# A change to a kernel

A Trainium2 kernel in raw Bass. Each change is traced through the code before it is run; then its result is given, and at the end why.

## The inputs

The reference program's inputs, by name, type and shape:

~~~text
L0_attn_x: float32 [2, 1024, 128]
L0_attn_Wq: float32 [128, 128]
L0_attn_bq: float32 [128]
L0_attn_Wk: float32 [128, 128]
L0_attn_bk: float32 [128]
L0_attn_Wv: float32 [128, 128]
L0_attn_bv: float32 [128]
L0_attn_Wa: float32 [16, 128]
L0_attn_ba: float32 [16]
L0_attn_Wb: float32 [16, 128]
L0_attn_bb: float32 [16]
L0_attn_conv_q: float32 [128, 1, 4]
L0_attn_conv_k: float32 [128, 1, 4]
L0_attn_conv_v: float32 [128, 1, 4]
L0_attn_Wo: float32 [128, 128]
L0_attn_bo: float32 [128]
L0_ffn_w_gate: float32 [352, 128]
L0_ffn_w_up: float32 [352, 128]
L0_ffn_w_down: float32 [128, 352]
L1_attn_Wqkv: float32 [128, 384]
L1_attn_bqkv: float32 [384]
L1_attn_Wproj: float32 [128, 128]
L1_attn_bproj: float32 [128]
L1_ffn_gate_w: float32 [128, 8]
L1_ffn_sh_gate: float32 [128, 256]
L1_ffn_sh_up: float32 [128, 256]
L1_ffn_sh_down: float32 [256, 128]
L1_ffn_rt_gate: float32 [8, 128, 256]
L1_ffn_rt_up: float32 [8, 128, 256]
L1_ffn_rt_down: float32 [8, 256, 128]
~~~

## The kernel

This version passes the check below. Parts that the changes do not touch are left out, as marked.

~~~python
import concourse.bass as bass
from concourse import mybir
from contextlib import ExitStack
F32 = mybir.dt.float32
BF16 = mybir.dt.bfloat16
I32 = mybir.dt.int32
ALU = mybir.AluOpType
ACT = mybir.ActivationFunctionType
AX = mybir.AxisListType
BATCH, SEQ, D = 2, 1024, 128
TOKENS = BATCH * SEQ
P = 128
TILES = TOKENS // P
BANK = 512
LN_EPS = 1e-5
FF = 352
QBLOCK = 16
KT = [(0, 128), (128, 128), (256, FF - 256)]
EXPONENT_BITS = 0x7F800000
ONE_BELOW = 1.0 - 2.0 ** -24
# ... lines 21 to 23 left out
def wait(eng, sem, value):
    if not isinstance(value, int) or value > 0:
        eng.wait_ge(sem, value)
class Chain:
    def __init__(self, eng, sem):
        self.eng, self.sem, self.n = eng, sem, 0
    def mark(self, instruction):
        instruction.then_inc(self.sem, 1)
        self.n += 1
        return self.n
    def link(self, instruction):
        self.mark(instruction)
        self.eng.wait_ge(self.sem, self.n)
class Kernel:
    def __init__(self, nc, ctx):
        self.nc, self.ctx, self.stage = nc, ctx, 0
        self.x = self.sb("residual", [P, TILES, D])
        self.stats = self.sb("ln_stats", [P, TILES, 6])
        self.eps = self.sb("ln_eps", [P, 1])
        self.ident = self.sb("ident", [P, P])
        self.stage_sems = None
        self.s_ident = self.sem("s_ident")
    def ffn_weights(self, ctx):
        self.gu_wT = self.sb("gu_wT", [P, 2 * FF], ctx=ctx)
# ... lines 48 to 52 left out
    def sb(self, name, shape, dt=F32, ctx=None):
        return (ctx or self.ctx).enter_context(self.nc.sbuf_tensor(name, shape, dt))
    def ps(self, name, shape, dt=F32, ctx=None):
        return (ctx or self.ctx).enter_context(self.nc.psum_tensor(name, shape, dt))
    def sem(self, name):
        if self.stage_sems is None:
            return self.ctx.enter_context(self.nc.semaphore(name))
        self.stage_sems.append(self.nc.alloc_semaphore(name=name))
        return self.stage_sems[-1]
# ... lines 62 to 68 left out
def keep_busy(k, bank, count):
    for _ in range(count):
        k.nc.tensor.matmul(bank, k.ident[:, :], k.ident[:, :].unsqueeze(1).to_broadcast([P, BANK // P, P]), start=True, stop=True)
class Norm:
    def __init__(self, k, tag, ctx, xn=None):
        self.k, self.nc = k, k.nc
        self.stats = k.stats
        self.tmp = k.sb(f"ln_tmp{tag}", [P, 5, TILES], ctx=ctx)
        self.mean = k.sb(f"mean{tag}", [P, TILES], ctx=ctx)
        self.rstd = k.sb(f"rstd{tag}", [P, TILES], ctx=ctx)
        self.std = k.sb(f"std{tag}", [P, TILES], ctx=ctx)
        self.xn = xn if xn is not None else k.sb(f"xn{tag}", [P, TILES, D], ctx=ctx)
        self.s_var = k.sem(f"s_var{tag}")
        self.s_std = k.sem(f"s_std{tag}")
        self.s_rstd = k.sem(f"s_rstd{tag}")
        self.s_xn = k.sem(f"s_xn{tag}")
    def on_vector_stats(self, ch):
        nc, st, tmp = self.nc, self.stats, self.tmp
        ch.mark(nc.vector.tensor_tensor(tmp[:, 0, :], st[:, :, 1], st[:, :, 4], ALU.add))
        ch.mark(nc.vector.tensor_tensor(tmp[:, 1, :], st[:, :, 1], st[:, :, 4], ALU.subtract))
        ch.link(nc.vector.tensor_tensor(tmp[:, 2, :], st[:, :, 2], st[:, :, 5], ALU.add))
        ch.mark(nc.vector.tensor_scalar(self.mean[:, :], tmp[:, 0, :], 0.5, None, ALU.mult))
        ch.link(nc.vector.tensor_tensor(tmp[:, 3, :], tmp[:, 1, :], tmp[:, 1, :], ALU.mult))
        nc.vector.scalar_tensor_tensor(tmp[:, 4, :], tmp[:, 3, :], D / 4, tmp[:, 2, :], ALU.mult, ALU.add).then_inc(self.s_var, 1)
    def on_scalar(self, act):
        act.preload_act_table(ACT.Sqrt)
        act.wait_ge(self.s_var, 1)
        self.nc.scalar.activation(self.std[:, :], self.tmp[:, 4, :], ACT.Sqrt, bias=self.k.eps[:, 0:1], scale=1.0 / D).then_inc(self.s_std, 1)
    def on_vector_rstd(self, dve):
        dve.wait_ge(self.s_std, 1)
        self.nc.vector.reciprocal(self.rstd[:, :], self.std[:, :]).then_inc(self.s_rstd, 1)
    def on_vector_apply(self, dve, at=0, count=TILES):
        dve.wait_ge(self.s_rstd, 1)
        for t in range(at, at + count):
# ... lines 103 to 116 stand in the diff
        return ap.rearrange("p (b e) -> p b e", e=QBLOCK)
    def spread(self, ap):
# ... lines 119 to 147 stand in the diff
        self.k, self.nc, self.a, self.delta = k, k.nc, a, delta
        self.raw = k.sb("w_raw", [P, self.WIDTH], ctx=ctx)
        self.quantised = k.sb("w_quantised", [P, self.WIDTH], ctx=ctx)
        self.q = Quant(k, "w", self.WIDTH, ctx)
        self.turned = [gu[:, 0, 0], gu[:, 0, 1], gu[:, 1, 0]]
        (self.s_x, self.s_w, self.s_dve, self.s_y, self.s_round, self.s_wq, self.s_tp, self.s_ready) = (
            k.sem(n) for n in ("s_x", "s_w", "s_wdve", "s_wy", "s_wround", "s_wq", "s_wtp", "s_wready"))
    def on_sync(self, sp):
        raw, a = self.raw, self.a
        sp.dma_start(raw[:, 6 * D:], a["w_down"]).then_inc(self.s_w, 16)
        for m, w in enumerate((a["w_gate"], a["w_up"])):
            sp.dma_start(raw[:, (3 * m) * D:(3 * m + 2) * D].rearrange("p (t c) -> p t c", t=2),
                         w[0:2 * P, :].rearrange("(t p) c -> p t c", p=P)).then_inc(self.s_w, 16)
            sp.dma_start(raw[0:FF - 2 * P, (3 * m + 2) * D:(3 * m + 3) * D], w[2 * P:FF, :]).then_inc(self.s_w, 16)
# ... lines 162 to 164 left out
    def on_gpsimd(self, pool):
# ... lines 166 to 171 left out
        pool.wait_ge(self.s_y, 1)
        self.q.on_gpsimd_round(0).then_inc(self.s_round, 1)
        pool.wait_ge(self.s_round, 1)
        self.q.on_gpsimd_scale(self.quantised[:, :], 0).then_inc(self.s_wq, 1)
    def on_vector(self, dve):
        nc, ch = self.nc, Chain(dve, self.s_dve)
        for m in range(2):
            ins = nc.vector.memset(self.raw[FF - 2 * P:P, (3 * m + 2) * D:(3 * m + 3) * D], 0.0)
        ch.link(ins)
        self.delta.on_vector(dve)
        dve.wait_ge(self.s_w, 5 * 16)
        self.q.on_vector(ch, self.raw[:, :], 0, self.s_y)
        dve.wait_ge(self.s_x, 16)
# ... lines 185 to 193 left out
        ins.then_inc(self.s_tp, 1)
    def on_scalar(self, act):
        nc, k = self.nc, self.k
        act.wait_ge(self.s_tp, 1)
        for m in range(2):
            nc.scalar.copy(k.gu_wT[:, m * FF:(m + 1) * FF], self.turned[m][:, 0:FF])
        nc.scalar.activation(k.down_wT[:, 0:2, :].rearrange("p t c -> p (t c)"), self.turned[2][:, 0:2 * D], ACT.Identity, scale=0.5)
        nc.scalar.activation(k.down_wT[0:KT[2][1], 2, :], self.turned[2][0:KT[2][1], 2 * D:3 * D], ACT.Identity, scale=0.5
                             ).then_inc(self.s_ready, 1)
def fp4_ffn(k, tag, a, moe=None, delta=None, causal=None):
    nc = k.nc
    PAIRS = TILES // 2
# ... lines 206 to 231 stand in the diff
                def _(sp):
                    prepare.on_sync(sp)
            if moe:
                @block.sync
                def _(sp):
                    moe.on_sync(k, sp, a)
                    causal.on_sync(sp, a)
            @block.vector
            def _(dve):
                chx, chh = Chain(dve, s_xdve), Chain(dve, s_hdve)
# ... lines 242 to 254 stand in the diff
                if prepare:
                    nc.vector.memset(k.eps[:, :], LN_EPS)
                    own.link(k.tile_stats(0, TILES))
                ln.on_vector_stats(own)
                ln.on_vector_rstd(dve)
# ... lines 260 to 271 stand in the diff
                k.tile_stats(2 * (LAST - 1), 2)
                for n, s in enumerate((1, 0)):
                    dve.wait_ge(s_res, PAIRS + n)
                    k.tile_stats(2 * LAST + s, 1)
            @block.gpsimd
# ... lines 277 to 307 stand in the diff
                    pe.wait_ge(s_xq, g + 1)
                    wait(pe, s_hqT, evicted)
                    wait(pe, s_xqT, g - 1)
                    for t in range(XTILES):
                        ins = nc.tensor.transpose(tp[:, g % 2, t * P:(t + 1) * P], xq[:, g % 2, t * P:(t + 1) * P], k.ident[:, :])
                    ins.then_inc(s_xtp, 1)
                def gate_up(j):
                    pe.wait_ge(s_xqT, j // 2 + 1)
                    wait(pe, s_h, j)
# ... lines 317 to 324 stand in the diff
                    pe.wait_ge(s_hq, j + 1)
                    pe.wait_ge(s_xqT, XG if j > 1 else XG - 1)
                    wait(pe, s_hqT, j)
                    for s in range(2):
                        for t, (o, n) in enumerate(KT):
                            ins = nc.tensor.transpose(tp[0:n, s, t * P:(t + 1) * P], hq[:, s, o:o + n], k.ident[:, :])
# ... lines 331 to 338 stand in the diff
                    pe.wait_ge(s_hqT, j + 1)
                    for s in range(2):
                        for t, (o, n) in enumerate(KT):
                            ins = nc.tensor.matmul(y[:, j % 2, s * D:(s + 1) * D], hqT[0:n, s, t, :], k.down_wT[0:n, t, :],
                                                   start=False, stop=(t == len(KT) - 1), skip_group_check=True)
                    ins.then_inc(s_yd, 1)
                def turn_last(s):
                    if s == 1:
                        pe.wait_ge(s_hq1, 1)
                    else:
                        pe.wait_ge(s_hq, PAIRS)
                    wait(pe, s_hqT, LAST)
                    for t, (o, n) in enumerate(KT):
                        ins = nc.tensor.transpose(tp[0:n, s, t * P:(t + 1) * P], hq[:, s, o:o + n], k.ident[:, :])
                    ins.then_inc(s_tp, 1)
                def project_last(s):
                    pe.wait_ge(s_res, LAST - s)
                    nc.tensor.matmul(y[:, s, 0:D], k.ident[:, :], k.x[:, 2 * LAST + s, :], start=True, stop=False, skip_group_check=True)
                    pe.wait_ge(s_hqT, PAIRS + 1 - s)
                    for t, (o, n) in enumerate(KT):
                        ins = nc.tensor.matmul(y[:, s, 0:D], hqT[0:n, s, t, :], k.down_wT[0:n, t, :], start=False, stop=(t == len(KT) - 1),
                                               skip_group_check=True)
                    ins.then_inc(s_yd, 1)
                if prepare:
                    prepare.on_tensor(pe)
                else:
                    keep_busy(k, y[:, 0, :], 9)
                turn_x(0, 0)
                if prepare:
                    pe.wait_ge(prepare.s_ready, 1)
                    pe.wait_ge(prepare.s_x, 16)
                gate_up(0)
                turn_x(1, 0)
                turn_x(2, 0)
                gate_up(1)
                for j in range(PAIRS):
                    if j + 2 < PAIRS:
                        gate_up(j + 2)
                    else:
                        pe.wait_ge(s_h, PAIRS)
                        keep_busy(k, gu[:, 0, 0, :], 1)
                    if j == LAST:
                        turn_last(1)
                        turn_last(0)
                        project_last(1)
                        project_last(0)
                        keep_busy(k, gu[:, 0, 0, :], 1)
                        break
                    turn_h(j)
                    if j in XAFTER:
                        turn_x(XAFTER[j], j + 1)
                    residual(j)
                    project(j)
            @block.scalar
            def _(act):
                def columns(g):
                    act.wait_ge(s_xtp, g + 1)
                    nc.scalar.copy(xqT[:, g * XTILES * P:(g + 1) * XTILES * P], tp[:, g % 2, :]).then_inc(s_xqT, 1)
                def gate(j):
                    act.wait_ge(s_gu, j + 1)
                    wait(act, s_h, j)
                    nc.scalar.activation(silu[:, :, :], gu[:, :, 0, 0:FF], ACT.Silu).then_inc(s_silu, 1)
                def residual(j):
                    act.wait_ge(s_yd, j + 1)
                    nc.scalar.copy(k.x[:, 2 * j:2 * j + 2, :].rearrange("p t c -> p (t c)"), y[:, j % 2, 0:2 * D]).then_inc(s_res, 1)
                def hidden_columns(j):
                    act.wait_ge(s_tp, j + 1)
                    wait(act, s_yd, j)
                    nc.scalar.copy(hqT[:, :, 0:2, :].rearrange("p s t c -> p s (t c)"), tp[:, :, 0:2 * P])
                    nc.scalar.copy(hqT[0:KT[2][1], :, 2, :], tp[0:KT[2][1], :, 2 * P:3 * P]).then_inc(s_hqT, 1)
                if prepare:
                    delta.on_scalar(act)
                ln.on_scalar(act)
                act.preload_act_table(ACT.Silu)
                if prepare:
                    prepare.on_scalar(act)
                columns(0)
                gate(0)
                columns(1)
                columns(2)
                gate(1)
                for j in range(LAST):
                    if j + 2 < PAIRS:
                        gate(j + 2)
                    hidden_columns(j)
                    if j in XAFTER:
                        columns(XAFTER[j])
                    if j >= 1:
                        residual(j - 1)
                residual(LAST - 1)
                for n, s in enumerate((1, 0)):
                    act.wait_ge(s_tp, PAIRS + n)
                    nc.scalar.copy(hqT[:, s, 0:2, :].rearrange("p s c -> p (s c)"), tp[:, s, 0:2 * P])
                    nc.scalar.copy(hqT[0:KT[2][1], s, 2, :], tp[0:KT[2][1], s, 2 * P:3 * P]).then_inc(s_hqT, 1)
                for n, s in enumerate((1, 0)):
                    act.wait_ge(s_yd, PAIRS + n)
                    nc.scalar.copy(k.x[:, 2 * LAST + s, :], y[:, s, 0:D]).then_inc(s_res, 1)
HEADS = 16
DH = D // HEADS
TAPS = 4
CHUNK = 32
CHUNKS = SEQ // CHUNK
NC = BATCH * CHUNKS
PAIRS = CHUNK // 2
NORM_EPS = 1e-6
class Delta:
    def __init__(self, k, ctx):
        self.k, self.nc = k, k.nc
        self.same_head = k.sb("same_head", [P, P], ctx=ctx)
        self.channel = k.sb("channel", [P, DH], ctx=ctx)
        self.ones = k.sb("ones", [P, 1], ctx=ctx)
        self.pick = k.sb("pick", [P, DH, P], ctx=ctx)
        self.place = k.sb("place", [P, DH, P], ctx=ctx)
        self.wT = k.sb("d_wT", [P, 3, P], ctx=ctx)
        self.gT = k.sb("d_gT", [P, 2, HEADS], ctx=ctx)
        self.bias = k.sb("d_bias", [P, 5], ctx=ctx)
        self.taps = k.sb("d_taps", [P, 3, TAPS], ctx=ctx)
        self.woT = k.sb("d_woT", [P, P], ctx=ctx)
        self.bo = k.sb("d_bo", [P, P], ctx=ctx)
        self.q_norm = k.sb("d_q_norm", [P, 2, TILES], ctx=ctx)
        self.q_scale = k.sb("d_q_scale", [P, TILES], ctx=ctx)
        self.s_mask, self.s_maskv, self.s_w = k.sem("s_mask"), k.sem("s_maskv"), k.sem("s_dw")
        self.LOADS = 15
    def on_sync(self, sp, w):
# ... lines 463 to 470 left out
        sp.dma_start(self.bo[:, :], w["bo"].to_broadcast([P, P])).then_inc(self.s_w, 16)
# ... lines 472 to 483 left out
    def on_vector(self, dve):
        nc, k = self.nc, self.k
        dve.wait_ge(k.s_ident, 2)
        nc.vector.tensor_reduce(self.channel[:, :], k.ident[:, :].rearrange("p (h e) -> p e h", e=DH), AX.X,
                                ALU.add).then_inc(self.s_maskv, 1)
    def on_scalar(self, act):
# ... lines 490 to 492 left out
        for e in range(DH):
            nc.scalar.activation(self.pick[:, e, :], self.same_head[:, :], ACT.Identity, scale=self.channel[:, e:e + 1])
# ... lines 495 to 524 left out
def delta_front(k, delta, kT, decay, nab, bv, qpad, qdiag, xnT):
# ... lines 526 to 535 left out
    with ExitStack() as ctx:
        ln = Norm(k, "_d", ctx)
# ... lines 538 to 552 left out
        (s_ldve, s_tp, s_xT, s_pad, s_sel, s_g, s_diag, s_pj, s_used, s_dve, s_cvk, s_key, s_sqk, s_cvv, s_cvlast, s_value, s_ss, s_rt,
         s_inv, s_back, s_fin) = (k.sem(n) for n in (
             "s_dldve", "s_dtp", "s_dxT", "s_dpad", "s_sel", "s_dg", "s_diag", "s_dpj", "s_used", "s_ddve", "s_cvk", "s_dkey",
             "s_sqk", "s_cvv", "s_cvlast", "s_value", "s_ss", "s_rt", "s_inv", "s_back", "s_dfin"))
        with nc.Block() as block:
            @block.gpsimd
            def _(pool):
# ... lines 560 to 564 left out
                pool.wait_ge(ln.s_xn, TILES)
                for m in range(2):
                    nc.gpsimd.tensor_copy(gwide[:, m, :].rearrange("p (h d) -> p h d", d=DH),
                                          delta.gT[:, m, :].unsqueeze(2).to_broadcast([P, HEADS, DH])).then_inc(s_g, 1)
            @block.tensor
            def _(pe):
                def turn(g):
                    wait(pe, s_xT, g - 1)
                    for t in range(GROUP * g, GROUP * (g + 1)):
                        pe.wait_ge(ln.s_xn, t + 1)
                        ins = nc.tensor.transpose(tp[:, g % 2, (t % GROUP) * P:(t % GROUP + 1) * P], ln.xn[:, t, :], k.ident[:, :])
                    ins.then_inc(s_tp, 1)
                def project(n):
                    m, c = PROJECTED[n]
                    wait(pe, s_xT, c + 1)
                    wait(pe, s_used, n - 3)
# ... lines 581 to 600 left out
                def key_factors(c):
                    pe.wait_ge(s_inv, 1)
                    wait(pe, s_fin, c - 1)
                    for s in range(GROUP * c, GROUP * (c + 1)):
                        ins = nc.tensor.matmul(tp[:, c % 2, (s % GROUP) * P:(s % GROUP + 1) * P],
                                               k.ident[0:TILES, s:s + 1].to_broadcast([TILES, P]), norm[:, 2, :], start=True, stop=True)
# ... lines 607 to 633 left out
            def _(act):
                def columns(g):
                    act.wait_ge(s_tp, g + 1)
                    nc.scalar.copy(xnT[:, g * BANK:(g + 1) * BANK], tp[:, g % 2, :]).then_inc(s_xT, 1)
# ... lines 638 to 643 left out
                def key(b):
                    at = slice(b * SEQ, (b + 1) * SEQ)
# ... lines 646 to 655 left out
                ln.on_scalar(act)
                act.preload_act_table(ACT.Silu)
                for j in range(TAPS):
                    nc.scalar.activation(diag[:, j, :], k.ident[:, :], ACT.Identity, scale=delta.taps[:, V, j:j + 1]).then_inc(s_diag, 1)
                for j in range(TAPS):
                    nc.scalar.activation(qdiag[:, j, :], k.ident[:, :], ACT.Identity, scale=delta.taps[:, Q, j:j + 1])
                act.wait_ge(s_pad, 2)
                columns(0)
                columns(1)
                projected(0)
                columns(2)
                projected(1)
                columns(3)
# ... lines 669 to 686 left out
            def _(dve):
                ch = Chain(dve, s_dve)
                def taps(m, b, dst, done):
                    dve.wait_ge(s_used, (0, 0, NB)[m] + PER_SEQ * (b + 1))
                    for j in range(TAPS):
                        src, by = pad[m][:, b, j:SEQ + j], delta.taps[:, m, j:j + 1]
                        if j == 0:
                            ins = nc.vector.tensor_scalar(dst, src, by, None, ALU.mult)
                        else:
                            ins = nc.vector.scalar_tensor_tensor(dst, src, by, dst, ALU.mult, ALU.add)
# ... lines 697 to 706 left out
                dve.wait_ge(ln.s_xn, TILES)
# ... lines 708 to 715 left out
                nc.vector.reciprocal(norm[:, 2, :], norm[:, 1, :]).then_inc(s_inv, 1)
# ... lines 717 to 741 left out
def delta_scan(k, delta, hist, qT, kT, decay, nab, bv, s1, qpad, qdiag, xnT):
# ... lines 743 to 749 left out
    with ExitStack() as ctx:
# ... lines 751 to 759 left out
        s_made, s_taken, s_square, s_qsum, s_qroot, s_qn = (
            k.sem(n) for n in ("s_query_made", "s_query_taken", "s_square", "s_qsum", "s_qroot", "s_qn"))
# ... lines 762 to 766 left out
        s_init, s_key, s_kk, s_cross, s_ga, s_aa, s_ub = (
            k.sem(n) for n in ("s_init", "s_key", "s_kk", "s_cross", "s_ga", "s_aa", "s_ub"))
        s_prod, s_sum, s_u, s_y, s_w, s_o1, s_o2, s_dec, s_added, s_state, s_kept = (
            [k.sem(f"{n}{kind}") for kind in range(2)]
# ... lines 771 to 775 left out
        def halves(ap):
# ... lines 777 to 779 left out
        def spread(ap):
            return ap.unsqueeze(1).to_broadcast([P, DH, NC])
        with nc.Block() as block:
            @block.gpsimd
            def _(pool):
                def factors(p):
                    nc.gpsimd.tensor_tensor(aa[:, p, :], decay[:, 2 * p, :], decay[:, 2 * p + 1, :], ALU.mult).then_inc(s_aa, 1)
                def decays(kind, p):
                    wait(pool, s_state[kind], p)
                    pool.wait_ge(s_aa, p + 1)
                    nc.gpsimd.tensor_tensor(decayed[:, kind], before(kind, p), spread(aa[:, p, :]), ALU.mult).then_inc(s_dec[kind], 1)
                def add_first(kind, p):
                    pool.wait_ge(s_dec[kind], p + 1)
                    pool.wait_ge(s_o1[kind], p + 1)
                    nc.gpsimd.tensor_tensor(decayed[:, kind], decayed[:, kind], outer1[:, kind], ALU.add).then_inc(s_added[kind], 1)
                nc.gpsimd.memset(start[:, OWN], 0.0).then_inc(s_init, 1)
                nc.gpsimd.tensor_copy(start[:, THROUGH], delta.channel[:, :].unsqueeze(2).to_broadcast([P, DH, NC])).then_inc(s_init, 1)
                def join_own(p):
                    pool.wait_ge(s_added[OWN], p + 1)
                    pool.wait_ge(s_o2[OWN], p + 1)
                    nc.gpsimd.tensor_tensor(hist[:, OWN, p], decayed[:, OWN], outer2_own[:, :, :], ALU.add).then_inc(s_state[OWN], 1)
# ... lines 801 to 840 left out
            def _(pe):
# ... lines 842 to 847 left out
                def add_rows(kind, p):
                    pe.wait_ge(s_prod[kind], p + 1)
                    wait(pe, s_kept[kind], p)
# ... lines 851 to 854 left out
                def query_project(c, half):
                    wait(pe, s_taken, c)
# ... lines 857 to 859 left out
                def query_conv(c, n):
                    half, j = n // TAPS, n % TAPS
# ... lines 862 to 912 left out
            def _(dve):
                def product(kind, p):
                    dve.wait_ge(s_key, p + 1)
                    wait(dve, s_state[kind], p)
# ... lines 917 to 919 left out
                def weights(kind, p):
                    two = slice(2 * p, 2 * p + 2)
                    dve.wait_ge(s_sum[kind], p + 1)
                    u = sums[:, kind, 1]
                    nc.vector.tensor_tensor(u, sums[:, kind, 0], nab[:, two, :], ALU.mult).then_inc(s_u[kind], 1)
                    dve.wait_ge(s_u[kind], p + 1)
                    if kind == OWN:
                        u = sums[:, kind, 2]
                        nc.vector.tensor_tensor(u, sums[:, kind, 1], bv[:, two, :], ALU.add).then_inc(s_ub, 1)
                        dve.wait_ge(s_ub, p + 1)
                    nc.vector.tensor_tensor(wt[:, kind, 0:2, :], u[:, 0, :].unsqueeze(1).to_broadcast([P, 2, NC]), ga[:, p],
                                            ALU.mult).then_inc(s_y[kind], 1)
                    dve.wait_ge(s_y[kind], p + 1)
                    nc.vector.tensor_tensor(wt[:, kind, 2, :], u[:, 1, :], wt[:, kind, 0, :], ALU.add).then_inc(s_w[kind], 1)
                def outers(kind, p):
# ... lines 935 to 938 left out
                    wait(dve, s_state[kind], p)
                    nc.vector.tensor_tensor(halves(second), halves(spread(wt[:, kind, 2, :])), key(p, 1),
                                            ALU.mult).then_inc(s_o2[kind], 1)
                def join_through(p):
                    dve.wait_ge(s_o2[THROUGH], p + 1)
                    dve.wait_ge(s_added[THROUGH], p + 1)
                    nc.vector.tensor_tensor(hist[:, THROUGH, p], decayed[:, THROUGH], outer2[:, THROUGH], ALU.add).then_inc(s_state[THROUGH], 1)
# ... lines 946 to 967 left out
                nc.vector.tensor_scalar(delta.q_norm[:, 1, :], delta.q_norm[:, 0, :], NORM_EPS, None, ALU.add).then_inc(s_qn, 1)
                dve.wait_ge(s_qn, 1)
                nc.vector.reciprocal(delta.q_scale[:, :], delta.q_norm[:, 1, :])
def delta_starts(k, delta, hist, first, qT, qa, decay, s1, qw, z, zT, za, zw, spare):
    nc = k.nc
    LAST = PAIRS - 1
# ... lines 974 to 977 left out
    with ExitStack() as ctx:
# ... lines 979 to 982 left out
        S = k.sb("S", [P, 2, BATCH, P], ctx=ctx)
        psR = k.ps("psR", [P, 2, BANK // P, P], ctx=ctx)
        psS = k.ps("psS", [P, 2, BANK // P, P], ctx=ctx)
        s_qa = k.sem("s_qa")
        s_ends, s_fin, s_chain, s_R, s_T, s_S, s_z, s_cleared, s_early = (
            k.sem(n) for n in ("s_ends", "s_fin2", "s_chain", "s_R", "s_T", "s_S", "s_z", "s_first_cleared", "s_early"))
        by_chunk = hist[:, :, LAST].rearrange("p k e (b n) -> p k b n e", b=BATCH)
        with nc.Block() as block:
# ... lines 991 to 1039 left out
            def _(dve):
                def weigh_own(n):
# ... lines 1042 to 1045 left out
                    to, by = (state, qT[:, 2 * p + 1, :]) if second else (first[:, p + 1], qa[:, p + 1, :])
                    nc.vector.tensor_tensor(to, state, by.unsqueeze(1).to_broadcast([P, DH, NC]), ALU.mult)
                for c in range(CHUNKS - 1):
# ... lines 1049 to 1053 left out
                    nc.vector.tensor_tensor(R[:, (c + 1) % 2], psR[:, c % 2, 0:BATCH],
                                            delta.same_head[:, :].unsqueeze(1).to_broadcast([P, BATCH, P]), ALU.mult).then_inc(s_R, 1)
# ... lines 1056 to 1059 left out
            def _(act):
                def spread(c):
                    if c >= RING:
                        act.wait_ge(s_chain, c - RING + 1)
                    if c >= DIRECT:
                        act.wait_ge(s_ends, 2)
                        nc.scalar.copy(fin[:, c % RING].rearrange("p k b (h e) -> p (k b) h e", e=DH),
                                       ends[:, c].rearrange("p k b e -> p (k b) e").unsqueeze(2).to_broadcast([P, 2 * BATCH, HEADS, DH])
                                       ).then_inc(s_fin, 1)
                    else:
                        for kind in range(2):
                            nc.scalar.copy(fin[:, c % RING, kind].rearrange("p b (h e) -> p b h e", e=DH),
                                           by_chunk[:, kind, :, c, :].unsqueeze(2).to_broadcast([P, BATCH, HEADS, DH])).then_inc(s_fin, 1)
# ... lines 1073 to 1085 left out
    at = slice(c * BANK // CHUNK, (c + 1) * BANK // CHUNK)
    return (zT[:, :, at].rearrange("p t n -> p n t"), z[:, c * BANK:(c + 1) * BANK].rearrange("p (n t) -> p n t", t=CHUNK))
def z_scaled(pool, k, zT, za, zw, decay, w1, c):
    at = slice(c * BANK // CHUNK, (c + 1) * BANK // CHUNK)
# ... lines 1090 to 1094 left out
def delta_out(k, delta, hist, first, z, kT, decay, w1, qw, zT, za, zw, oT, spare):
# ... lines 1096 to 1099 left out
    LAST = PAIRS - 1
# ... lines 1101 to 1103 left out
    with ExitStack() as ctx:
        ps = k.ps("out_ps", [P, NB, 2, PAIRS, PERB], ctx=ctx)
        through = k.sb("through", [P, 2, LAST, DH, PERB], ctx=ctx)
        extra = spare[:, 0:8, :].rearrange("p t n -> p (t n)").rearrange("p (a q n) -> p a q n", a=2, q=PAIRS)
        s_joined = k.sem("s_joined")
        s_res, s_z, s_za, s_first, s_weighed, s_ready, s_dots, s_extra, s_o, s_copied, s_y = (
            k.sem(n) for n in ("s_dres", "s_zcopied", "s_za", "s_first", "s_weighed", "s_ready", "s_dots", "s_extra", "s_o", "s_ocopied", "s_y"))
        oT = oT[:, :, :].rearrange("p t n -> p (t n)")
        def spread(ap, n):
            return ap.unsqueeze(2).to_broadcast([P, n, DH, PERB])
        def columns(c):
            return slice(c * PERB, (c + 1) * PERB)
        with nc.Block() as block:
# ... lines 1117 to 1123 left out
            def _(pe):
# ... lines 1125 to 1130 left out
                def dots(c):
                    to = z[:, c * BANK:c * BANK + BANK // 2]
                    nc.tensor.matmul(to, delta.same_head[:, :], qw[:, :, columns(c)], start=True, stop=False)
                    nc.tensor.matmul(to, delta.same_head[:, :], zw[:, :, columns(c)], start=False, stop=True).then_inc(s_dots, 1)
# ... lines 1135 to 1138 left out
                def project(n):
# ... lines 1140 to 1143 left out
                    ins.then_inc(s_y, 1)
# ... lines 1145 to 1167 left out
            def _(dve):
                for n, c in enumerate(ORDER):
# ... lines 1170 to 1173 left out
                    if n >= 2:
                        wait(dve, s_o, n - 1)
                    nc.vector.tensor_tensor(through[:, n % 2], late[:, 0:LAST], spread(za[:, 1:, at], LAST), ALU.mult).then_inc(s_first, 1)
                    dve.wait_ge(s_first, 2 * n + 1)
                    nc.vector.tensor_tensor(first[:, 1:, :, at], first[:, 1:, :, at], through[:, n % 2], ALU.add).then_inc(s_joined, 1)
                    nc.vector.tensor_tensor(late, late, spread(by_pair(zT[:, :, :])[:, :, 1, at], PAIRS), ALU.mult).then_inc(s_weighed, 1)
                    if n >= 1:
                        dve.wait_ge(s_weighed, n + 1)
                        nc.vector.tensor_tensor(hist[:, 0, :, :, at], hist[:, 0, :, :, at], late, ALU.add).then_inc(s_ready, 1)
# ... lines 1183 to 1186 left out
                    nc.vector.tensor_tensor(extra[:, n % 2, 0], extra[:, n % 2, 0], za[:, 0, at], ALU.add).then_inc(s_extra, 1)
                for n, c in enumerate(ORDER):
                    dve.wait_ge(s_y, n + 1)
# ... lines 1190 to 1192 left out
                    ins.then_inc(s_res, 1)
                    dve.wait_ge(s_res, n + 1)
# ... lines 1195 to 1205 left out
INNER = 256
HALVES = INNER // P
class Moe:
    def __init__(self, k, ctx):
        self.router = k.sb("m_router", [P, EXPERTS], ctx=ctx)
        self.shared_gu = k.sb("m_shared_gu", [P, 2, INNER], ctx=ctx)
        self.shared_down = k.sb("m_shared_down", [P, HALVES, D], ctx=ctx)
        self.gu = k.sb("m_gu", [P, EXPERTS, 2 * INNER], ctx=ctx)
        self.down = k.sb("m_down", [P, EXPERTS, HALVES * D], ctx=ctx)
        self.not_yet = k.sb("m_not_yet", [P, P], ctx=ctx)
        self.going = k.sb("m_going", [P, EXPERTS, TILES], ctx=ctx)
        self.ones = k.sb("m_ones", [P, P], ctx=ctx)
        self.falling = k.sb("m_falling", [P, EXPERTS], ctx=ctx)
        self.full = k.sb("m_full", [P, TILES], ctx=ctx)
        self.slot = k.sb("m_slot", [P, SLOTS], ctx=ctx)
        self.edge = k.sb("m_edge", [P, SLOTS], ctx=ctx)
        self.lane = k.sb("m_lane", [P, P], ctx=ctx)
        self.spare = k.sb("m_spare", [P, SLOTS], ctx=ctx)
        self.next = k.sb("m_next", [P, 1], ctx=ctx)
        self.s_w, self.s_c = k.sem("s_mw"), k.sem("s_mc")
        self.LOADS = 7
    def on_sync(self, k, sp, w):
# ... lines 1228 to 1231 left out
        for m, name in enumerate(("rt_gate", "rt_up")):
            sp.dma_start(self.gu[:, :, m * INNER:(m + 1) * INNER], w[name].rearrange("e p i -> p e i")).then_inc(self.s_w, 16)
# ... lines 1234 to 1250 left out
def moe_ffn(k, moe, rows_dram, result_dram, tag, out=None):
# ... lines 1252 to 1255 left out
    with ExitStack() as ctx:
        f = lambda name, shape, dt=F32: k.sb(f"{name}{tag}", shape, dt, ctx=ctx)
        ln = Norm(k, tag, ctx)
        xnT = f("xnT", [P, TOKENS])
        xs = f("xs", [P, TILES, D])
# ... lines 1261 to 1275 left out
        rowsT, silu, h, hT = f("rowsT", [P, 2, P]), f("r_silu", [P, 2, INNER]), f("r_h", [P, 2, INNER]), f("r_hT", [P, 2, INNER])
        back = f("back", [P, TILES, D])
        bank = k.ps(f"m_bank{tag}", [P, 8, BANK], ctx=ctx)
# ... lines 1279 to 1281 left out
        gu, tph, y, tpx = bank[:, 0:2, :], bank[:, 2:4, :], bank[:, 4:6, :], bank[:, 6:8, :]
        names = ("s_ndve", "s_ntp", "s_xnT", "s_lg", "s_top", "s_score", "s_hot", "s_cnt", "s_rdve", "s_xs", "s_kept", "s_slot", "s_number", "s_lane",
                 "s_found", "s_filled", "s_source", "s_target", "s_which", "s_sgu", "s_ssilu", "s_sh", "s_sy", "s_sres")
        (s_ndve, s_tp, s_xnT, s_lg, s_top, s_score, s_hot, s_cnt, s_dve, s_xs, s_kept, s_slot, s_number, s_lane, s_found, s_filled, s_source,
         s_target, s_which, s_sgu, s_ssilu, s_sh, s_sy, s_sres) = (k.sem(f"{n}{tag}") for n in names)
        names = ("s_added", "s_tx", "s_xT", "s_rgu", "s_rsilu", "s_rh", "s_th", "s_hT", "s_ry", "s_rres", "s_stored", "s_out")
        s_added, s_tx, s_xT, s_gu, s_silu, s_h, s_th, s_hT, s_y, s_res, s_stored, s_out = (k.sem(f"{n}{tag}") for n in names)
        s_rows = [k.sem(f"s_rows{j}{tag}") for j in range(SLOTS)]
        s_back = [k.sem(f"s_back{n}{tag}") for n in range(4)]
# ... lines 1291 to 1295 left out
        with nc.Block() as block:
            @block.sync
            def _(sp):
                for g in range(NB):
                    sp.wait_ge(s_xs, GROUP * (g + 1))
                    sp.dma_start(tiled(rows_dram)[:, GROUP * g:GROUP * (g + 1), :], xs[:, GROUP * g:GROUP * (g + 1), :]).then_inc(s_kept, 16)
# ... lines 1302 to 1311 left out
            def _(pool):
# ... lines 1313 to 1321 left out
                for j in range(SLOTS):
                    pool.wait_ge(s_res, j + 1)
# ... lines 1324 to 1327 left out
            def _(pe):
                def turn(g):
                    for t in range(GROUP * g, GROUP * (g + 1)):
                        pe.wait_ge(ln.s_xn, t + 1)
# ... lines 1332 to 1445 left out
            def _(act):
                def columns(j):
                    act.wait_ge(s_tx, j + 1)
                    if j >= 2:
                        act.wait_ge(s_gu, j - 1)
                    nc.scalar.copy(rowsT[:, j % 2, :], tpx[:, j % 2, 0:P]).then_inc(s_xT, 1)
# ... lines 1452 to 1600 left out
HALFQ = QT // 2
# ... lines 1602 to 1610 left out
BLOCKS = [x for p in range(HALFQ) for x in runs_of(p) + runs_of(QT - 1 - p)]
NST, NMX = len(ITEMS), len(BLOCKS) // HALFQ
# ... lines 1613 to 1622 left out
    at, out = 0, []
# ... lines 1624 to 1662 left out
class CausalWeights:
    LOADS = 6
    def __init__(self, k, ctx):
        self.qkv = k.sb("c_wqkv", [P, 3 * D], ctx=ctx)
        self.proj = k.sb("c_wp", [P, D], ctx=ctx)
        self.bias = k.sb("c_bias", [P, 2], ctx=ctx)
        self.wide = k.sb("c_wide", [P, 2, D], ctx=ctx)
        self.s_w = k.sem("s_cw")
# ... lines 1671 to 1677 left out
def causal_attention(k, weights, parts_dram, tag="_c"):
# ... lines 1679 to 1683 left out
    with ExitStack() as ctx:
# ... lines 1685 to 1708 left out
        YT = k.sb("YT", [P, BATCH, SEQ], ctx=ctx)
        den = k.sb("c_den", [P, 2 * P], ctx=ctx)
        rec = k.sb("c_rec", [P, 2 * P], ctx=ctx)
        bank = k.ps("c_bank", [P, 8, BANK], ctx=ctx)
        ln = Norm(k, tag, ctx)
# ... lines 1714 to 1749 left out
        def output_of(eng, h, g):
            par, b = divmod(g, BATCH)
            dst = YT[h * DH:(h + 1) * DH, b, :].rearrange("p (n two c) -> p two n c", two=2, c=P)[:, par]
            eng.dma_start(dst, OT[32 * g:32 * g + DH, h % 2, :].rearrange("p (n c) -> p n c", c=P)).then_inc(s_yt[h % 2], 16)
            eng.dma_start(den[h * DH + 2 * g:h * DH + 2 * g + 2, :], OT[32 * g + DH:32 * g + DH + 1, h % 2, :]).then_inc(s_yt[h % 2], 16)
        with nc.Block() as block:
# ... lines 1756 to 1926 left out
            def _(act):
                def columns(c):
                    act.wait_ge(s_t, c + 1)
                    nc.scalar.copy(xnT[:, c * BANK:(c + 1) * BANK], bank[:, c, :]).then_inc(s_xT, 1)
# ... lines 1931 to 1973 left out
            def _(pe):
# ... lines 1975 to 2005 left out
                def max_item(m):
                    h, blocks = m // NMX, BLOCKS[HALFQ * (m % NMX):HALFQ * (m % NMX + 1)]
# ... lines 2008 to 2146 left out
~~~

## The check

Each version is built for the chip and then run in the instruction-level simulator with its race detector on. The run must end, and the outputs must be finite and agree with the reference within bounds. A version can fail by a data race, a semaphore race, a deadlock, NaN or inf, wrong values, a read of memory that it has not written, or a refusal by the build. The simulator fills memory that was never written with NaN and refuses most reads of bytes that still belong to an earlier tile.

## Change 1, to the kernel above

~~~diff
--- before.py
+++ after.py
@@ -103,14 +103,12 @@
             self.nc.vector.tensor_scalar(self.xn[:, t, :], self.k.x[:, t, :], self.mean[:, t:t + 1],
                                          self.rstd[:, t:t + 1], ALU.subtract, ALU.mult).then_inc(self.s_xn, 1)
 class Quant:
-    LINKS = 6
-    SCALED = 4
-    def __init__(self, k, tag, width, ctx, spare=None):
+    def __init__(self, k, tag, width, ctx, ahead=1):
         self.nc, self.w, self.nb = k.nc, width, width // QBLOCK
-        small = spare if spare is not None else k.sb(f"q_small{tag}", [P, 2 * self.nb], ctx=ctx)[:, :]
-        self.amax, self.inv = small[:, 0:self.nb], small[:, self.nb:2 * self.nb]
-        self.scale = k.sb(f"q_scale{tag}", [P, 2, self.nb], ctx=ctx)
-        self.xs = k.sb(f"q_xs{tag}", [P, width], ctx=ctx)
+        self.amax = k.sb(f"q_amax{tag}", [P, self.nb], ctx=ctx)
+        self.inv = k.sb(f"q_inv{tag}", [P, ahead, self.nb], ctx=ctx)
+        self.scale = k.sb(f"q_scale{tag}", [P, 3, self.nb], ctx=ctx)
+        self.xs = k.sb(f"q_xs{tag}", [P, ahead, width], ctx=ctx)
         self.magic = k.sb(f"q_magic{tag}", [P, 2, width], ctx=ctx)
         self.y = k.sb(f"q_y{tag}", [P, 2, width], ctx=ctx)
     def blocks(self, ap):
@@ -119,29 +117,36 @@
         return ap.unsqueeze(2).to_broadcast([P, self.nb, QBLOCK])
     def half(self, s):
         return slice(s * self.w // 2, (s + 1) * self.w // 2)
-    def on_vector(self, ch, src, slot, s_y, halves=False):
-        nc, xs, magic = self.nc, self.xs[:, :], self.magic[:, slot, :]
-        ch.link(nc.vector.tensor_reduce(self.amax, self.blocks(src), AX.X, ALU.max, apply_absolute_value=True))
-        ch.link(nc.vector.tensor_scalar(self.scale[:, slot, :], self.amax, 1.0 / 6.0, 1e-12, ALU.mult, ALU.max))
-        ch.link(nc.vector.reciprocal(self.inv, self.scale[:, slot, :]))
-        ch.link(nc.vector.tensor_tensor(self.blocks(xs), self.blocks(src), self.spread(self.inv), ALU.mult))
+    def inverse(self, ch, src, n, at=0):
+        nc = self.nc
+        ch.link(nc.vector.tensor_reduce(self.amax[:, :], self.blocks(src), AX.X, ALU.max, apply_absolute_value=True))
+        ch.link(nc.vector.tensor_scalar(self.scale[:, n % 3, :], self.amax[:, :], 1.0 / 6.0, 1e-12, ALU.mult, ALU.max))
+        return nc.vector.reciprocal(self.inv[:, at, :], self.scale[:, n % 3, :])
+    def divide(self, eng, src, at=0):
+        return eng.tensor_tensor(self.blocks(self.xs[:, at, :]), self.blocks(src), self.spread(self.inv[:, at, :]), ALU.mult)
+    def lifted(self, ch, n, s_y, halves=False, at=0):
+        nc, xs, magic, y = self.nc, self.xs[:, at, :], self.magic[:, n % 2, :], self.y[:, n % 2, :]
         ch.link(nc.vector.tensor_scalar(magic.bitcast(I32), xs.bitcast(I32), EXPONENT_BITS, None, ALU.bitwise_and))
         ch.link(nc.vector.tensor_scalar(magic, magic, 1.0, GRID_MAGIC, ALU.max, ALU.mult))
         if not halves:
-            nc.vector.scalar_tensor_tensor(self.y[:, slot, :], xs, ONE_BELOW, magic, ALU.mult, ALU.add).then_inc(s_y, 1)
+            nc.vector.scalar_tensor_tensor(y, xs, ONE_BELOW, magic, ALU.mult, ALU.add).then_inc(s_y, 1)
             return
-        at = [self.half(s) for s in range(2)]
-        nc.vector.scalar_tensor_tensor(self.y[:, slot, at[0]], xs[:, at[0]], ONE_BELOW, magic[:, at[0]], ALU.mult, ALU.add).then_inc(s_y, 1)
-        ch.link(nc.vector.scalar_tensor_tensor(self.y[:, slot, at[1]], xs[:, at[1]], ONE_BELOW, magic[:, at[1]], ALU.mult, ALU.add))
-        ch.link(nc.vector.tensor_tensor(self.y[:, slot, at[1]], self.y[:, slot, at[1]], magic[:, at[1]], ALU.subtract))
-    def on_gpsimd_round(self, slot, at=slice(None)):
-        return self.nc.gpsimd.tensor_tensor(self.y[:, slot, at], self.y[:, slot, at], self.magic[:, slot, at], ALU.subtract)
-    def on_gpsimd_scale(self, dst, slot):
-        return self.nc.gpsimd.tensor_tensor(self.blocks(dst), self.blocks(self.y[:, slot, :]),
-                                            self.spread(self.scale[:, slot, :]), ALU.mult)
-    def scale_half(self, eng, dst, slot, s):
-        by = self.scale[:, slot, s * self.nb // 2:(s + 1) * self.nb // 2].unsqueeze(2).to_broadcast([P, self.nb // 2, QBLOCK])
-        return eng.tensor_tensor(self.blocks(dst), self.blocks(self.y[:, slot, self.half(s)]), by, ALU.mult)
+        one, two = (self.half(s) for s in range(2))
+        nc.vector.scalar_tensor_tensor(y[:, one], xs[:, one], ONE_BELOW, magic[:, one], ALU.mult, ALU.add).then_inc(s_y, 1)
+        ch.link(nc.vector.scalar_tensor_tensor(y[:, two], xs[:, two], ONE_BELOW, magic[:, two], ALU.mult, ALU.add))
+        ch.link(nc.vector.tensor_tensor(y[:, two], y[:, two], magic[:, two], ALU.subtract))
+    def on_vector(self, ch, src, n, s_y):
+        ch.link(self.inverse(ch, src, n))
+        ch.link(self.divide(self.nc.vector, src))
+        self.lifted(ch, n, s_y)
+    def on_gpsimd_round(self, n, at=slice(None)):
+        return self.nc.gpsimd.tensor_tensor(self.y[:, n % 2, at], self.y[:, n % 2, at], self.magic[:, n % 2, at], ALU.subtract)
+    def on_gpsimd_scale(self, dst, n):
+        return self.nc.gpsimd.tensor_tensor(self.blocks(dst), self.blocks(self.y[:, n % 2, :]),
+                                            self.spread(self.scale[:, n % 3, :]), ALU.mult)
+    def scale_half(self, eng, dst, n, s):
+        by = self.scale[:, n % 3, s * self.nb // 2:(s + 1) * self.nb // 2].unsqueeze(2).to_broadcast([P, self.nb // 2, QBLOCK])
+        return eng.tensor_tensor(self.blocks(dst), self.blocks(self.y[:, n % 2, self.half(s)]), by, ALU.mult)
 class Prepare:
     WIDTH = 6 * D + FF
     def __init__(self, k, a, delta, gu, ctx):
@@ -206,26 +211,27 @@
     LAST = PAIRS - 1
     XG = 4
     XTILES = TILES // XG
-    XAFTER = {1: 3}
+    XAFTER = {0: XG - 1}
     with ExitStack() as ctx:
         W2 = 2 * FF
         ln = Norm(k, tag, ctx)
         xqT = k.sb(f"xqT{tag}", [P, TOKENS], ctx=ctx)
         xq = k.sb(f"xq{tag}", [P, 2, XTILES * D], ctx=ctx)
         silu = k.sb(f"silu{tag}", [P, 2, FF], ctx=ctx)
-        h = k.sb(f"h{tag}", [P, 2, FF], ctx=ctx)
+        h = k.sb(f"h{tag}", [P, 2, 2, FF], ctx=ctx)
         hq = k.sb(f"hq{tag}", [P, 2, FF], ctx=ctx)
         hqT = k.sb(f"hqT{tag}", [P, 2, len(KT), P], ctx=ctx)
         gu = k.ps(f"gu{tag}", [P, 2, 2, BANK], ctx=ctx)
         prepare = Prepare(k, a, delta, gu, ctx) if delta else None
         tp = k.ps(f"htp{tag}", [P, 2, BANK], ctx=ctx)
         y = k.ps(f"y{tag}", [P, 2, BANK], ctx=ctx)
-        qx = Quant(k, f"x{tag}", XTILES * D, ctx, y[:, 1, 2 * D:2 * D + 2 * XTILES * D // QBLOCK])
-        qh = Quant(k, f"h{tag}", W2, ctx, gu[:, 1, 1, FF:FF + 2 * W2 // QBLOCK])
+        qx = Quant(k, f"x{tag}", XTILES * D, ctx)
+        qh = Quant(k, f"h{tag}", W2, ctx, ahead=2)
+        pair = lambda j: h[:, j % 2].rearrange("p s c -> p (s c)")
         names = ("s_ldve", "s_xdve", "s_xy", "s_xround", "s_xq", "s_xtp", "s_xqT", "s_gu", "s_silu", "s_h", "s_hdve", "s_hy",
-                 "s_hround", "s_hq", "s_htp", "s_hqT", "s_yd", "s_res", "s_hq1")
+                 "s_hround", "s_hq", "s_htp", "s_hqT", "s_yd", "s_res", "s_hq1", "s_hinv", "s_hxs")
         (s_ldve, s_xdve, s_xy, s_xround, s_xq, s_xtp, s_xqT, s_gu, s_silu, s_h, s_hdve, s_hy, s_hround, s_hq, s_tp, s_hqT,
-         s_yd, s_res, s_hq1) = (k.sem(f"{n}{tag}") for n in names)
+         s_yd, s_res, s_hq1, s_hinv, s_hxs) = (k.sem(f"{n}{tag}") for n in names)
         with nc.Block() as block:
             if prepare:
                 @block.sync
@@ -242,13 +248,17 @@
                 def quantise_x(g):
                     wait(dve, ln.s_xn, (g + 1) * XTILES)
                     wait(dve, s_xq, g - 1)
-                    qx.on_vector(chx, ln.xn[:, g * XTILES:(g + 1) * XTILES, :].rearrange("p t c -> p (t c)"), g % 2, s_xy)
-                def quantise_h(j):
+                    qx.on_vector(chx, ln.xn[:, g * XTILES:(g + 1) * XTILES, :].rearrange("p t c -> p (t c)"), g, s_xy)
+                def inverse_h(j):
                     dve.wait_ge(s_silu, j + 1)
-                    nc.vector.tensor_tensor(h[:, :, :], silu[:, :, :], gu[:, :, 1, 0:FF], ALU.mult).then_inc(s_h, 1)
+                    nc.vector.tensor_tensor(h[:, j % 2], silu[:, :, :], gu[:, :, 1, 0:FF], ALU.mult).then_inc(s_h, 1)
                     dve.wait_ge(s_h, j + 1)
+                    wait(dve, s_hq, j - 2)
+                    qh.inverse(chh, pair(j), j, j % 2).then_inc(s_hinv, 1)
+                def lifted_h(j):
+                    dve.wait_ge(s_hxs, j + 1)
                     wait(dve, s_hq, j - 1)
-                    qh.on_vector(chh, h[:, :, :].rearrange("p s c -> p (s c)"), j % 2, s_hy, j == LAST)
+                    qh.lifted(chh, j, s_hy, j == LAST, j % 2)
                 if prepare:
                     prepare.on_vector(dve)
                 own = Chain(dve, s_ldve)
@@ -260,12 +270,14 @@
                 ln.on_vector_apply(dve)
                 for g in range(XG - 1):
                     quantise_x(g)
+                inverse_h(0)
+                quantise_x(XG - 1)
                 for j in range(PAIRS):
-                    quantise_h(j)
-                    if j in XAFTER:
-                        quantise_x(XAFTER[j])
+                    if j + 1 < PAIRS:
+                        inverse_h(j + 1)
+                    lifted_h(j)
                 dve.wait_ge(s_tp, LAST)
-                qh.scale_half(nc.vector, hq[:, 1, :], LAST % 2, 1).then_inc(s_hq1, 1)
+                qh.scale_half(nc.vector, hq[:, 1, :], LAST, 1).then_inc(s_hq1, 1)
                 dve.wait_ge(s_res, PAIRS - 2)
                 k.tile_stats(0, 2 * (PAIRS - 2))
                 dve.wait_ge(s_res, LAST)
@@ -277,31 +289,36 @@
             def _(pool):
                 def finish_x(g):
                     pool.wait_ge(s_xy, g + 1)
-                    qx.on_gpsimd_round(g % 2).then_inc(s_xround, 1)
+                    qx.on_gpsimd_round(g).then_inc(s_xround, 1)
                     pool.wait_ge(s_xround, g + 1)
                     wait(pool, s_xtp, g - 1)
-                    qx.on_gpsimd_scale(xq[:, g % 2, :], g % 2).then_inc(s_xq, 1)
+                    qx.on_gpsimd_scale(xq[:, g % 2, :], g).then_inc(s_xq, 1)
+                def divide_h(j):
+                    pool.wait_ge(s_hinv, j + 1)
+                    wait(pool, s_hy, j - 1)
+                    qh.divide(nc.gpsimd, pair(j), j % 2).then_inc(s_hxs, 1)
                 def finish_h(j):
                     pool.wait_ge(s_hy, j + 1)
-                    qh.on_gpsimd_round(j % 2).then_inc(s_hround, 1)
+                    qh.on_gpsimd_round(j).then_inc(s_hround, 1)
                     pool.wait_ge(s_hround, j + 1)
                     wait(pool, s_tp, j)
-                    qh.on_gpsimd_scale(hq[:, :, :].rearrange("p s c -> p (s c)"), j % 2).then_inc(s_hq, 1)
+                    qh.on_gpsimd_scale(hq[:, :, :].rearrange("p s c -> p (s c)"), j).then_inc(s_hq, 1)
                 if prepare:
                     prepare.on_gpsimd(pool)
                 if moe:
                     moe.on_gpsimd(k, pool)
                 for g in range(XG - 1):
                     finish_x(g)
+                divide_h(0)
+                finish_x(XG - 1)
                 for j in range(LAST):
+                    divide_h(j + 1)
                     finish_h(j)
-                    if j in XAFTER:
-                        finish_x(XAFTER[j])
                 pool.wait_ge(s_hy, PAIRS)
-                qh.on_gpsimd_round(LAST % 2, qh.half(0)).then_inc(s_hround, 1)
+                qh.on_gpsimd_round(LAST, qh.half(0)).then_inc(s_hround, 1)
                 pool.wait_ge(s_hround, PAIRS)
                 pool.wait_ge(s_tp, LAST)
-                qh.scale_half(nc.gpsimd, hq[:, 0, :], LAST % 2, 0).then_inc(s_hq, 1)
+                qh.scale_half(nc.gpsimd, hq[:, 0, :], LAST, 0).then_inc(s_hq, 1)
             @block.tensor
             def _(pe):
                 def turn_x(g, evicted):
@@ -317,8 +334,6 @@
                     for s in range(2):
                         xt = xqT[:, (2 * j + s) * P:(2 * j + s + 1) * P]
                         for m in range(2):
-                            if j >= 1 and s == m == 1:
-                                pe.wait_ge(s_hdve, Quant.LINKS * (j - 1) + Quant.SCALED)
                             ins = nc.tensor.matmul(gu[:, s, m, 0:FF], xt, k.gu_wT[:, m * FF:(m + 1) * FF], start=True, stop=True)
                     ins.then_inc(s_gu, 1)
                 def turn_h(j):
@@ -331,8 +346,6 @@
                     ins.then_inc(s_tp, 1)
                 def residual(j):
                     wait(pe, s_res, j - 1)
-                    if j == 1:
-                        pe.wait_ge(s_xdve, Quant.LINKS * (XG - 1) + Quant.SCALED)
                     nc.tensor.matmul(y[:, j % 2, 0:2 * D], k.ident[:, :], k.x[:, 2 * j:2 * j + 2, :].rearrange("p t c -> p (t c)"),
                                      start=True, stop=False, skip_group_check=True)
                 def project(j):
~~~

### Trace

1. The diff, hunk by hunk.
- `Quant`: the spare PSUM slice goes; `amax`, `inv` (`ahead` slots), `scale` (3 slots) and `xs` (`ahead` slots) become SBUF tensors. `on_vector` splits into `inverse`, `divide`, `lifted`; slots are taken from `n % 3` and `n % 2`.
- FFN setup: `XAFTER` goes from `{1: 3}` to `{0: XG - 1}`, which is `{0: 3}`; `h` gets two slots; `s_hinv` and `s_hxs` are new.
- Vector: `quantise_h` becomes `inverse_h` and `lifted_h`, one pair ahead; `quantise_x(3)` moves before the pair loop.
- GpSimd: `divide_h` is new; `finish_x(3)` moves before the pair loop.
- Tensor: two waits on `Quant.LINKS`/`Quant.SCALED` are removed, in `gate_up` and `residual`.

2. Removed waits. They protected quantiser scratch in `gu[:, 1, 1, FF:...]` and `y[:, 1, 2 * D:...]`. Both `Quant` calls now use `k.sb`, so no Vector access to those slices remains. `LINKS` and `SCALED` have no remaining printed use. `gate_up(j)` still waits `s_h >= j`, which covers Vector's read of `gu` for pair j-1. Closed.

3. Legality and space. `divide(nc.gpsimd, ...)` reads `h` and `inv` and writes `xs`, all SBUF; the Trainium skill bars GpSimd from PSUM. Shapes agree: `pair(j)` is [P, 704], in 44 blocks of 16. Growth per partition: `h` 2816 bytes; the h quantiser 792 floats = 3168 bytes if `scale` goes 88 to 132, `amax` 44 and `inv` 88 are added, and `xs` gains 704. Those sum to 44 + 44 + 88 + 704 = 880 floats, so the figure is 3520 bytes. The x quantiser adds 32 + 32 + 32 = 96 floats, 384 bytes, and the preparation one 70 floats, 280 bytes. The growth is about 7 KB and the total cannot be formed from the printed lines.

4. The two-slot buffers of h. `inverse_h(j)` writes `h[:, j % 2]` and `inv` slot `j % 2`; is `divide_h(j-2)` finished with them? `inverse_h(j)` follows `lifted_h(j-2)` on Vector, whose `dve.wait_ge(s_hxs, j + 1)` with j-2 gives `s_hxs >= j-1`. For j=2 that is 1, the end of `divide_h(0)`. `scale[j % 3]` was last read for pair j-3, and `wait(dve, s_hq, j - 2)` covers that: at j=3, `s_hq >= 1`. `xs[j % 2]` is rewritten by `divide_h(j)` after `wait(pool, s_hy, j - 1)`, thus after `lifted_h(j-2)` read it. At j=7 the bound is 6. `magic` and `y` slot `j % 2` are guarded by `s_hq >= j-1`. `amax` is linked from writer to reader to the next step. These close.

5. First reads. `divide_h(j)` reads `inv` after `s_hinv >= j+1`, raised by the reciprocal itself. Its `h` operand was written before `dve.wait_ge(s_h, j + 1)` on the same path. `lifted_h(j)` reads `xs` after `s_hxs >= j+1`. The final half scaling reads `y` after linked instructions on Vector, and GpSimd's half after `s_hy >= 8`. Closed.

6. Does the new order lock? Vector reaches `inverse_h(0)` after `quantise_x(2)`. `quantise_x(2)` needs `s_xq >= 1`; `gate(0)` needs only `turn_x(0)`, `columns(0)` and `gate_up(0)`. GpSimd `finish_x(3)` needs `s_xtp >= 2`, which `turn_x(1)` raises after `gate_up(0)`. In the loop at j=0, Tensor's `gate_up(2)` needs `s_h >= 2` from `inverse_h(1)`, which needs `gate(1)` and `gate_up(1)`, with `s_h >= 1`. At j=1, `inverse_h(2)` needs `gate(2)`, behind `gate_up(2)`. At j=6, GpSimd does `divide_h(7)` before `finish_h(6)`, while Vector does `inverse_h(7)` (needs `s_hq >= 5`) before `lifted_h(6)`. No cycle appears.

7. The moved turn of x group 3. Tensor now runs, for j=0: `gate_up(2)`, `turn_h(0)`, `turn_x(3, 1)`, `residual(0)`, `project(0)`; then `gate_up(3)` and `turn_h(1)`. `turn_x(3, 1)` writes `tp[:, 1, :]` with `wait(pe, s_hqT, 1)`, so `hidden_columns(0)` has emptied both banks, and `s_xqT >= 2`. That write is ordered.

8. Who empties that bank before the next writer? ScalarE does so in `columns(3)`: `nc.scalar.copy(xqT[...], tp[:, g % 2, :]).then_inc(s_xqT, 1)`, raising `s_xqT` to 4. The next writer is `turn_h(1)`, whose s=1 transposes write `tp[0:n, 1, ...]`, bank 1. Its wait is the unchanged `pe.wait_ge(s_xqT, XG if j > 1 else XG - 1)`: for j=1 this is 3. That value is reached at `columns(2)`, long before. In the old order `turn_x(3, 2)` followed `turn_h(1)`, so 3 sufficed there and 4 was needed first at j=2.

9. Could another wait order `columns(3)` before `turn_h(1)`? ScalarE order is `gate(2)`, `hidden_columns(0)`, `columns(3)`, `gate(3)`. A wait helps only if it needs ScalarE at or beyond `columns(3)`.
- `project(0)`: `s_hqT >= 1`, from `hidden_columns(0)`, which precedes it.
- `residual(0)`: `wait(pe, s_res, -1)` does nothing.
- `gate_up(3)`: `s_xqT >= 2` and `s_h >= 3`; the latter is `inverse_h(2)`, needing `s_silu >= 3` from `gate(2)`, also earlier.
- `turn_h(1)`: `s_hq >= 2` and `s_hqT >= 1`. `finish_h(1)` needs `lifted_h(1)` (`s_hy >= 2`) and `s_tp >= 1`. On GpSimd, `divide_h(2)` comes before it and needs `s_hinv >= 3`, from `inverse_h(2)`. Vector runs `inverse_h(2)` before `lifted_h(1)`, so only `gate(2)` is reached again. `inverse_h(3)`, which would need `gate(3)`, comes after.
None reaches `columns(3)`. The transposes of pair 1 may overwrite bank 1 while, or before, ScalarE copies it.

10. Effect. The write and the read share bank 1 and the same partitions with no ordering. The PSUM page of the Trainium skill says two engines on one bank and quadrant must be kept apart by semaphore, the chip raising `PSUM_COLLISION` otherwise. If the copy loses altogether, x columns of tiles 12 to 15 are also wrong. Timing might separate them in one run, but the missing order exists on every schedule.

11. Remaining places. `turn_h(2)` waits `s_xqT >= 4`, and `gate_up(6)` needs 4, both reachable. `turn_last` writes `tp` after `s_hqT >= 7`. Nothing else opens.

12. Ranking: the unordered write in `turn_h(1)` against the read in `columns(3)` of `tp` bank 1 is the one fault found, and it follows from a wait left at 3 when `XAFTER` moved. The forecast is a data race reported on `tp`, ahead of any value comparison.

Verdict before the run: it fails with a data race (chance of passing: 5 in 100).

### Result

The version failed with a data race.

~~~text
PsumBankConflict: PSUM bank conflict (core 0): PE WRITE(htp_f1) and the earlier Activation READ(htp_f1) both use PSUM bank 5, partitions 0-31, and nothing orders them: the earlier instruction is Activation instruction #30 and engine PE is only synchronized with Activation instructions through #29.
Prior Instruction I-727 : ACT TensorCopy wait:S[s_xtp_f1]>=4 out=[dt.float32@xqT_f1_set+1536:[[2048, 128], [1, 512]]] in=[dt.float32@htp_f1_set+512:[[1024, 128], [1, 512]]]  update:S[s_xqT_f1]++1
Current Instruction I-528 :  PE Matmult out=[dt.float32@htp_f1_set+512:[[1024, 128], [1, 128]]] in=[dt.float32@ident_set:[[128, 128], [1, 128]], dt.float32@hq_f1_set+352:[[704, 128], [1, 128]]] start_tensor_calc=True stop_tensor_calc=True is_transpose=True tile_size=(128, 128) tile_position=(0, 0) 
~~~

## Trying a fix

Steps 8 and 9 found it: `htp_f1` at +512 is `tp` bank 1; the `s_xtp_f1>=4` reader is `columns(3)`, Activation #30, while PE is ordered only through #29. `turn_h(1)`, writing from `hq_f1` +352, must wait for `s_xqT` at 4.

~~~diff
--- before.py
+++ after.py
@@ -339,5 +339,5 @@
                 def turn_h(j):
                     pe.wait_ge(s_hq, j + 1)
-                    pe.wait_ge(s_xqT, XG if j > 1 else XG - 1)
+                    pe.wait_ge(s_xqT, XG if j > 0 else XG - 1)
                     wait(pe, s_hqT, j)
                     for s in range(2):
~~~

For j=1 the wait becomes 4, raised by `columns(3)` itself, so its read precedes the transposes. `turn_h(0)` must keep 3, since `turn_x(3, 1)` follows it on Tensor. No cycle arises: `columns(3)` needs only `turn_x(3, 1)` and, through ScalarE order, `gate(2)` and `hidden_columns(0)`, all fed before `turn_h(1)`. The build reached simulation, which makes a space refusal unlikely; a later fault in the reordered pair loop remains a small risk. Chance of passing: 93 in 100.

The patched version passed the check.

The pass bears out the raised wait and the forecast: `columns(3)` now precedes `turn_h(1)` and the run ended. The patch cures the fault and keeps the whole change; no chip ran the patched version. It gives up the overlap of `turn_h(1)`'s s=0 transposes, which write bank 0, with that copy of bank 1; a wait for 4 placed before the s=1 transposes would also do.

## Why change 1 failed

The deciding rule is the check's demand for order between two engines on one PSUM bank and quadrant. The Trainium skill's PSUM page says a TensorE write meeting a ScalarE access there raises `PSUM_COLLISION`, and that a colliding read mostly returns wrong data. A chip would be exposed when the two overlap, and also when the transposes land before the copy. Before the change, Tensor's own order protected the bank: `turn_x(3, 2)` came after `turn_h(1)`.

The trace in hindsight. The forecast was right. Steps 8 and 9 decided it, and the run of the patched version bears them out: the one wait that they name was the only line altered.

Step 3 first gives "792 floats = 3168 bytes"; the true sum is 880 floats, 3520 bytes, as the same step then states. Step 1 says that `scale` and `xs` become SBUF tensors, but the first kernel already made both with `k.sb`. `scale` grew from two slots to three, and `xs` gained a slot only in the h quantiser; it was `amax` and `inv` of the x and h quantisers that left PSUM. Step 10 goes too far with "tiles 12 to 15": the s=1 transposes write columns 0 to 383 of the bank, the last 128 of them on 96 partitions only. A copy that came wholly after them would be wrong for tiles 12 and 13 and for the first 96 partitions of tile 14, and right for tile 15.

Step 3 could not total the space because of left-out lines; that the simulator ran shows the build accepted the version. The failing run stopped before it could settle the absence of a deadlock in step 6 or the later places in step 11. The patched version's run ended and passed, and its one altered line asks for the same count as before for every pair but pair 1, which agrees with both steps.

To carry over. When a stage that uses a shared buffer is moved among the buffer's users, check again that the next writer is ordered after the last read of what the moved stage wrote, whether by its own wait or through another path.
